# A change to a kernel

A Trainium2 kernel in raw Bass. Each change is traced through the code before it is run; then its result is given, and at the end why.

## The inputs

The reference program's inputs, by name, type and shape:

~~~text
L0_attn_x: float32 [2, 1024, 128]
L0_attn_ln_w: float32 [128]
L0_attn_ln_b: float32 [128]
L0_attn_qkv_w: float32 [384, 128]
L0_attn_qkv_b: float32 [384]
L0_attn_out_w: float32 [128, 128]
L0_attn_out_b: float32 [128]
L0_ffn_w_gate: float32 [352, 128]
L0_ffn_w_up: float32 [352, 128]
L0_ffn_w_down: float32 [128, 352]
L1_attn_gamma: float32 [1, 1, 128]
L1_attn_beta: float32 [1, 1, 128]
L1_attn_w_qkv: float32 [128, 384]
L1_attn_w_out: float32 [128, 128]
L1_attn_b_out: float32 [128]
L1_ffn_router_w: float32 [160, 128]
L1_ffn_expert_bias: float32 [160]
L1_ffn_w_gate: float32 [160, 64, 128]
L1_ffn_w_down: float32 [160, 128, 64]
L1_ffn_w_gate_shared: float32 [64, 128]
L1_ffn_w_down_shared: float32 [128, 64]
~~~

## The kernel

This version passes the check below. Parts that the changes do not touch are left out, as marked.

~~~python
import concourse.bass as bass
from concourse import mybir
from contextlib import ExitStack
F32 = mybir.dt.float32
F32R = mybir.dt.float32r
F16 = mybir.dt.float16
BF16 = mybir.dt.bfloat16
I32 = mybir.dt.int32
ALU = mybir.AluOpType
ACT = mybir.ActivationFunctionType
AX = mybir.AxisListType
P = 128
# ... lines 13 to 16 left out
):
    B, N, D = x.shape
    T = B * N
    NT = T // P
    NB = N // P
    GT = 4
    NG = NT // GT
    CH = 512
    NC = T // CH
    CB = N // CH
    H0, HD0 = 16, 8
    HG = 4
    NHG = H0 // HG
    NBH = B * NHG
    SCALE0 = float(HD0) ** 0.5
    I0 = w_gate.shape[0]
    FP, FA = 88, I0 // 88
    BLK = 16
# ... lines 35 to 39 left out
    NE, INTER, _ = e_gate.shape
# ... lines 41 to 47 left out
    with es:
        def sb(name, shape, dt, stack=es):
            return stack.enter_context(nc.sbuf_tensor(name, shape, dt))
        def sem(name):
            return es.enter_context(nc.semaphore(name))
        PS = es.enter_context(nc.psum_tensor("PS", [P, 8, 512], F32))
        def bank(k):
            return PS[:, k, :]
        ident = sb("ident", [P, P], F32)
        ident16 = sb("ident16", [P, P], F16)
        identb = sb("identb", [P, P], BF16)
        X = sb("X", [P, NT, D], F32)
        XN = sb("XN", [P, NT, D], F32)
        Hn = sb("Hn", [P, NT, D], F32)
        HT = sb("HT", [P, T], F32)
# ... lines 63 to 68 left out
        cols = sb("cols", [P, 4], F32)
        qkvb = sb("qkvb", [P, 3 * D], F32)
        outb = sb("outb", [P, D], F32)
# ... lines 72 to 75 left out
        rt_raw = sb("rt_raw", [80, 2, D], F32)
        shg_raw = sb("shg_raw", [INTER, D], F32)
        shd_raw = sb("shd_raw", [P, INTER], F32)
        rT = sb("rT", [P, NE], F32)
        shgT = sb("shgT", [P, INTER], F32)
        shdT = sb("shdT", [INTER, P], F32)
        ph0 = ExitStack()
        qkvT = sb("qkvT", [P, 3 * D], F32, ph0)
        ss = sb("ss", [P, 2, GT * 32], F32, ph0)
        rt = sb("rt", [P, 2, GT * 32], F32, ph0)
# ... lines 86 to 93 stand in the diff
        rden = sb("rden", [P, 2, GT * HG], F32, ph0)
        guT = sb("guT", [P, 2, I0], F32, ph0)
        qy = sb("qy", [P, GT * I0], F32, ph0)
# ... lines 97 to 110 stand in the diff
        OS = sb("OS", [P, 2, CH], F32, ph0)
        outT = sb("outT", [P, D], F32, ph0)
        AO = sb("AO", [P, B, NB, NHG, HG * HD0], F32, ph0)
        dnT = sb("dnT", [FP, FA, P], F32, ph0)
# ... lines 115 to 126 stand in the diff
        XL = sb("XL", [P, T], F32R, ph1)
        EK = sb("EK", [P, B, N], F32, ph1)
        EKt = sb("EKt", [P, NT, P], F32, ph1)
        Q1 = sb("Q1", [P, T], F32, ph1)
        V1 = sb("V1", [P, NT, P], F32, ph1)
        O1 = sb("O1", [P, T], F32, ph1)
# ... lines 133 to 151 left out
        wdL = sb("wdL", [P, 2, P], F32R, ph1)
        SI = sb("SI", [P, 2, CH], F32, ph1)
        HM = sb("HM", [P, 4, CH], F32, ph1)
        HH = sb("HH", [P, 4, CH], F32R, ph1)
        HLo = sb("HLo", [P, 4, CH], F32R, ph1)
        MT = sb("MT", [P, T], F32, ph1)
# ... lines 158 to 165 stand in the diff
            "k_pe km_dve ek_act q_pe q_act v_pe v_act ekT_pe ekT_act cx_pe cx_dve o1_pe o1_act "
            "sh_pe sh_act hmask_pool res_pool cws0 cws1 cwl00 cwl01 cwl10 cwl11 wgl0 wgl1 wdl0 wdl1 wg_pe wgh_act wgl_dve "
            "g_pe d_pe s_act m_dve hi_act lo_dve mt_act fo_pe fo_dve stored"
        ).split()
        S = {n: sem(n) for n in names}
        ld_x = [S[f"ld_x{g}"] for g in range(NG)]
        st_dma = [S["st0_dma"], S["st1_dma"]]
        cw_dram = nc.dram_tensor("combine_weights", [NE, T], F32).ap()
        block = es.enter_context(nc.Block())
        x_t = x.rearrange("b n d -> (b n) d").rearrange("(t p) d -> p t d", p=P)
        out_t = out.rearrange("b n d -> (b n) d").rearrange("(t p) d -> p t d", p=P)
        col = lambda a: a.rearrange("(d o) -> d o", o=1)
# ... lines 178 to 188 stand in the diff
            eng.dma_start(wd_raw[:, q, :].rearrange("p (e i) -> p e i", e=2),
                          one(ed_v, j, "o h e i -> (o h) e i")).then_inc(S[f"wdl{q}"], 16)
        def load_combine(eng, j, q, half):
            c = slice(HALF * half, HALF * half + HALF)
            for e in range(2):
                row = cw_dram[bass.ds(j * 2 + e, 1), c]
                eng.dma_start(CWB[INTER * e:INTER * e + INTER, q, half, :], row.broadcast_to([INTER, HALF]))\
                   .then_inc(S[f"cwl{q}{half}"], 16)
        def one(a, j, form):
# ... lines 198 to 203 stand in the diff
        @block.sync
        def _(sp):
            for g in range(NG):
                sp.dma_start(X[:, GT * g:GT * g + GT, :], x_t[:, GT * g:GT * g + GT, :]).then_inc(ld_x[g], 16)
            sp.dma_start(qkvw_raw[:, :, :], qkv_w.rearrange("(a p) h -> p a h", p=P)).then_inc(S["ld_attn"], 16)
            sp.dma_start(outw_raw[:, :], out_w).then_inc(S["ld_attn"], 16)
            for n, a in enumerate((ln_w, ln_b)):
                sp.dma_start(cols[:, n:n + 1], col(a)).then_inc(S["ld_attn"], 16)
            sp.dma_start(qkvb[:, :], qkv_b.partition_broadcast(P)).then_inc(S["ld_attn"], 16)
            sp.dma_start(outb[:, :], out_b.partition_broadcast(P)).then_inc(S["ld_attn"], 16)
            for n, a in enumerate((w_gate, w_up)):
                sp.dma_start(gu_raw[:, FA * n:FA * n + FA, :], a.rearrange("(a p) h -> p a h", p=FP))\
                  .then_inc(S["ld_ffn"], 16)
            sp.dma_start(dn_raw[:, :], w_down).then_inc(S["ld_ffn"], 16)
            for n, a in enumerate((gamma, beta)):
                sp.dma_start(cols[:, 2 + n:3 + n], a.rearrange("a b d -> d (a b)")).then_inc(S["ld_l1"], 16)
            sp.dma_start(outb1[:, :], b_out1.partition_broadcast(P)).then_inc(S["ld_l1"], 16)
            sp.dma_start(ebias[:, :], expert_bias.partition_broadcast(P)).then_inc(S["ld_l1"], 16)
            sp.dma_start(w1[:, :], w_qkv1).then_inc(S["ld_l1"], 16)
            sp.dma_start(wo1[:, :], w_out1).then_inc(S["ld_l1"], 16)
            sp.dma_start(rt_raw[:, :, :], router_w.rearrange("(a p) h -> p a h", p=80)).then_inc(S["ld_l1"], 16)
# ... lines 225 to 237 stand in the diff
                load_down(sp, q, q)
            for half in range(2):
                c = slice(HALF * half, HALF * half + HALF)
                sp.wait_ge(S["ct_act"], NT // 4 * (half + 1))
                sp.dma_start(cw_dram[0:P, c], CWT[:, 0, c]).then_inc(S[f"cws{half}"], 16)
                sp.dma_start(cw_dram[P:NE, c], CWT[0:NE2, 1, c]).then_inc(S[f"cws{half}"], 16)
            for half in range(2):
                sp.wait_ge(S[f"cws{half}"], 32)
# ... lines 246 to 258 left out
            for g in range(NG):
                sp.wait_ge(S["fo_dve"], g + 1)
                sp.dma_start(out_t[:, GT * g:GT * g + GT, :], X[:, GT * g:GT * g + GT, :]).then_inc(S["stored"], 16)
            sp.wait_ge(S["stored"], 16 * NG)
        @block.gpsimd
        def _(pool):
            nc.gpsimd.memset(ident[:, :], 0.0)
            pool.drain()
            nc.gpsimd.affine_select(out=ident[:, :], in_=ident[:, :], compare_op=ALU.not_equal, fill=1.0,
                                    base=0, pattern=[[-1, P]], channel_multiplier=1).then_inc(S["consts"], 1)
            nc.gpsimd.memset(KM[:, :, :, :], 0.0).then_inc(S["km_zero"], 1)
            nc.gpsimd.memset(VS[:, :, :, :, :], 0.0)
            pool.drain()
            nc.gpsimd.memset(VS[:, :, :, :, HD0:HD0 + 1], 1.0)
            def stage_v(n, s):
# ... lines 274 to 279 stand in the diff
                    last = nc.gpsimd.tensor_scalar(XN[:, t, :], X[:, t, :], mv[:, t, 0:1], ir[:, 0, t:t + 1],
# ... lines 281 to 289 stand in the diff
                    stage_v(i * 2 + (2 + s), s)
            pool.wait_ge(S["x1_dve"], NT)
            nc.gpsimd.memset(hmask[:, :], 0.0)
            pool.drain()
            for h in range(H1):
# ... lines 295 to 298 left out
            pool.wait_ge(S["ld_l1"], 16 * 9)
            pool.wait_ge(S["h_dve"], 2 * NG)
            nc.gpsimd.tensor_tensor(X[:, :, :], X[:, :, :], XN[:, :, :], ALU.add)
            pool.drain()
            nc.gpsimd.tensor_tensor(X[:, :, :], X[:, :, :], outb1[:, :].unsqueeze(1).broadcast_to([P, NT, D]),
                                    ALU.add).then_inc(S["res_pool"], 1)
        @block.scalar
        def _(act):
            def copy(dst, src):
                return nc.scalar.activation(dst, src, ACT.Copy)
            def roots(n, g):
# ... lines 310 to 354 stand in the diff
            act.wait_ge(S["fw_pe"], 2)
            copy(dnT[:, :, :], bank(2)[0:FP, :].rearrange("p (a n) -> p a n", a=FA)).then_inc(S["fw_act"], 1)
            act.wait_ge(S["w2T_pe"], 1)
# ... lines 358 to 364 stand in the diff
            for t in range(NT):
                act.wait_ge(S["gu_pe"], t + 1)
                if t >= 2:
# ... lines 368 to 381 stand in the diff
                copy(XH[:, CH * g:CH * g + CH], bank(2)).then_inc(S["xH_act"], 1)
                act.wait_ge(S["h1_pe"], g + 1)
                nc.scalar.activation(HT[:, CH * g:CH * g + CH], bank(3), ACT.Identity,
                                     bias=cols[:, 3:4], scale=cols[:, 2:3]).then_inc(S["h1_act"], 1)
            act.wait_ge(S["ld_l1"], 16 * 9)
            for t in range(NT):
# ... lines 388 to 391 left out
                copy(aoT[:, t % 2, :], bank(6 + t % 2)[:, 0:P]).then_inc(S["ffT_act"], 1)
# ... lines 393 to 403 left out
            def by_expert(r):
# ... lines 405 to 407 left out
                copy(CWT[0:NE2, 1, c], bank(7)[0:NE2, 2 * P:4 * P]).then_inc(S["ct_act"], 1)
            def q1(c, k):
                act.wait_ge(S["q_pe"], c + 1)
                copy(Q1[:, CH * c:CH * c + CH], bank(k)).then_inc(S["q_act"], 1)
            def v1(g, k):
                act.wait_ge(S["v_pe"], g + 1)
                copy(V1[:, GT * g:GT * g + GT, :], bank(k).rearrange("p (t n) -> p t n", t=GT)).then_inc(S["v_act"], 1)
            def exp_k(b):
                act.wait_ge(S["km_dve"], b + 1)
                nc.scalar.activation(EK[:, b, :], PS[:, 0:CB, :], ACT.Exp,
                                     bias=kmax[:, b:b + 1], accum_out=ksum[:, b:b + 1]).then_inc(S["ek_act"], 1)
# ... lines 419 to 422 left out
            def o1(c, k):
                act.wait_ge(S["o1_pe"], c + 1)
                copy(O1[:, CH * c:CH * c + CH], bank(k)).then_inc(S["o1_act"], 1)
            def shared(c):
# ... lines 427 to 429 left out
                nc.scalar.activation(SHS[:, c % 2, :], bank(4 + c % 2)[0:INTER, :], ACT.Silu).then_inc(S["sh_act"], 1)
# ... lines 431 to 474 left out
            def high(slot, count):
                act.wait_ge(S["m_dve"], count + 1)
                copy(HH[:, slot % 4, :], HM[:, slot % 4, :]).then_inc(S["hi_act"], 1)
# ... lines 478 to 496 left out
            for c in range(NC):
                act.wait_ge(S["d_pe"], 2 * NC * (NP // 2))
                copy(MT[:, CH * c:CH * c + CH], bank(c)).then_inc(S["mt_act"], 1)
        @block.vector
        def _(dve):
            TT, TS, STT = nc.vector.tensor_tensor, nc.vector.tensor_scalar, nc.vector.scalar_tensor_tensor
            def norm_stats(g):
# ... lines 504 to 511 left out
                TS(ve[:, 1, gs], mv[:, gs, 1], 1.0 + EPS, EPS * EPS, ALU.mult, ALU.add).then_inc(S["var_dve"], 1)
# ... lines 513 to 523 left out
            def norm_roots(n, g):
                gs = slice(GT * g, GT * g + GT)
                dve.wait_ge(S["sd_act"], NG * n + g + 1)
# ... lines 527 to 529 left out
            def quantise(dst, src, parts, blocks):
                y = qy[0:parts, 0:blocks * BLK].rearrange("p (b k) -> p b k", k=BLK)
                e = qe[0:parts, 0:blocks * BLK].rearrange("p (b k) -> p b k", k=BLK)
                s, inv = qs[0:parts, 0:blocks], qi[0:parts, 0:blocks]
                wide = [parts, blocks, BLK]
                nc.vector.tensor_reduce(s, src, AX.X, ALU.max, apply_absolute_value=True)
                dve.drain()
                TS(s, s, 1.0 / GRID_MAX, 1e-12, ALU.mult, ALU.max)
                dve.drain()
                nc.vector.reciprocal(inv, s)
                dve.drain()
                nc.vector.tensor_scalar_mul(inv, inv, TIE_DOWN)
                dve.drain()
                TT(y, src, inv.unsqueeze(2).broadcast_to(wide), ALU.mult)
                dve.drain()
                TS(e.bitcast(I32), y.bitcast(I32), 0x7F800000, None, ALU.bitwise_and)
                dve.drain()
                nc.vector.tensor_scalar_max(e, e, 1.0)
                dve.drain()
                yf, ef = qy[0:parts, 0:blocks * BLK], qe[0:parts, 0:blocks * BLK]
                STT(yf, ef, MAGIC, yf, ALU.mult, ALU.add)
                dve.drain()
                STT(yf, ef, -MAGIC, yf, ALU.mult, ALU.add)
                dve.drain()
                return TT(dst, y, s.unsqueeze(2).broadcast_to(wide), ALU.mult)
            dve.sem_inc(S["oc_dve"], 2)
            dve.sem_inc(S["ao_dve"], 2)
# ... lines 557 to 559 left out
            for g in range(NG + 1):
# ... lines 561 to 563 left out
                if g >= 1:
                    norm_roots(0, g - 1)
                    for t in range(GT * g - GT, GT * g):
                        last = norm(Hn, 1, t)
                        if t == GT * g - GT:
                            last.then_inc(S["r1_dve"], 1)
                    last.then_inc(S["h_dve"], 1)
            def heads(g):
                for j in range(GT):
                    t = GT * g + j
                    b, k = t // NB, t % NB
                    dve.wait_ge(S["qkv_pe"], t + 1)
                    src = bank(4 + t % 2)
                    TT(QK[:, g % 2, 32 * j:32 * j + 32, :].rearrange("p h d -> p (h d)"), src[:, 0:2 * D],
                       qkvb[:, 0:2 * D], ALU.add)
# ... lines 579 to 589 stand in the diff
                dve.wait_ge(S["rt_act"], g + 1)
                qk = QK[:, g % 2, :, :]
# ... lines 592 to 653 stand in the diff
            def norms(tiles):
                for t in tiles:
                    norm(XN, 0, t)
                    last = norm(Hn, 1, t)
                if t % GT == GT - 1:
                    last.then_inc(S["h_dve"], 1)
            def x_low(g):
                dve.wait_ge(S["xH_act"], g + 1)
                c = slice(CH * g, CH * g + CH)
                TT(XL[:, c], bank(2), XH[:, c].bitcast(F32), ALU.subtract).then_inc(S["xL_dve"], 1)
            dve.wait_ge(S["hT_pe"], NG)
# ... lines 665 to 680 left out
            def logits(r):
# ... lines 682 to 684 left out
                src = bank(4 + r % 2)[:, 0:2 * NE].rearrange("p (t e) -> p t e", t=2)
# ... lines 686 to 707 left out
            def k_max(b):
                dve.wait_ge(S["k_pe"], CB * (b + 1))
# ... lines 710 to 746 left out
            def weigh(slot, count, loaded):
                q, half, c = slot // NC % 2, slot // 2 % 2, slot % 2
                dve.wait_ge(S["s_act"], count + 1)
                if c == 0:
                    dve.wait_ge(S[f"cwl{q}{half}"], loaded)
# ... lines 752 to 778 left out
            for g in range(NG):
                dve.wait_ge(S["fo_pe"], g + 1)
                xs = X[:, GT * g:GT * g + GT, :]
                TT(xs, xs, bank(4 + g).rearrange("p (t n) -> p t n", t=GT), ALU.add).then_inc(S["fo_dve"], 1)
        @block.tensor
        def _(pe):
            MM, TR = nc.tensor.matmul, nc.tensor.transpose
            pe.wait_ge(S["consts"], 1)
            pe.wait_ge(S["ld_attn"], 96)
            for a in range(3):
                last = TR(bank(0)[:, P * a:P * a + P], qkvw_raw[:, a, :], ident[:, :])
            last.then_inc(S["wT_pe"], 1)
            TR(bank(1)[:, 0:P], outw_raw[:, :], ident[:, :]).then_inc(S["wT_pe"], 1)
            for g in range(NG):
                pe.wait_ge(S["h_dve"], g + 1)
                if g >= 2:
                    pe.wait_ge(S["hT_act"], g - 1)
                for j in range(GT):
                    last = TR(bank(2 + g % 2)[:, P * j:P * j + P], Hn[:, GT * g + j, :], ident[:, :])
                last.then_inc(S["hT_pe"], 1)
            pe.wait_ge(S["wT_act"], 2)
            def qkv(g):
                pe.wait_ge(S["hT_act"], g + 1)
                for j in range(GT):
                    t = GT * g + j
                    if t >= 2:
                        pe.wait_ge(S["qkv_dve"], t - 1)
# ... lines 806 to 817 stand in the diff
                        q = Q4[:, g % 2, j, hs, :, :].rearrange("p c s d -> p (c s d)")
                        k = K4[:, g % 2, j, hs, :, :].rearrange("p c s d -> p (c s d)")
# ... lines 820 to 867 stand in the diff
                if u % UNITS == 0:
                    pe.wait_ge(st_dma[s], i * STAGE + STAGE)
                for h in range(2):
                    last = MM(PS[:, 2 * (u % 2) + h, :], KM[:, s, 2 * pair + h, P * k:P * k + P],
                              QS[:, s, CH * c:CH * c + CH], start=True, stop=True)
                last.then_inc(S["qk_pe"], 1)
            def values(i, k, half):
                s, gi, kk = k // KSTEPS, k // NB, k % NB
                if half == 0:
                    pe.wait_ge(S["exp_act"], i * (2 * UNITS) + (2 * k + 4))
                    if k % KSTEPS == 0:
                        pe.wait_ge(S["vs_pool"], i * 2 + (s + 1))
                    if kk == 0:
                        pe.wait_ge(S["oc_dve"], i * (2 * CB) + (gi + 1))
                cs = slice(256 * half, 256 * half + 256)
                for c in range(HG):
                    e = E[:, (2 * k + c // 2) % NE_SLOTS, :].rearrange("p (h q) -> p h q", h=2)
                    last = MM(PS[32 * c:32 * c + 32, 4 + gi % 2, cs], VS[:, s, kk, c, :], e[:, c % 2, cs],
                              start=(kk == 0 and half == 0), stop=(kk == NB - 1), skip_group_check=True)
                if half == 1:
                    last.then_inc(S["av_pe"], 1)
            def out_T(i, gi):
                pe.wait_ge(S["oc_dve"], i * (2 * CB) + (gi + 3))
                pe.wait_ge(S["ao_dve"], i * (2 * CB) + (gi + 1))
                for j in range(GT):
# ... lines 893 to 908 stand in the diff
                if t >= 2:
                    pe.wait_ge(S["ffT_act"], t - 1)
                for a in range(FA):
                    TR(bank(4 + t % 2)[0:FP, P * a:P * a + P], HF[:, t, FP * a:FP * a + FP], ident[:, :])
                b, k = t // NB, t % NB
                TR(bank(6 + t % 2)[:, 0:P], AO[:, b, k, :, :].rearrange("p n w -> p (n w)"), ident[:, :])\
# ... lines 915 to 923 left out
            def x_T(g):
                pe.wait_ge(S["h_dve"], NG + g + 1)
# ... lines 926 to 969 left out
            def q_T(c, k):
                MM(bank(k), w1[:, 0:D], HT[:, CH * c:CH * c + CH], start=True, stop=True).then_inc(S["q_pe"], 1)
# ... lines 972 to 1063 left out
            def gate(slot, count, q):
# ... lines 1065 to 1070 left out
                MM(o, wgL[:, q, :], XH[:, c], start=False, stop=True).then_inc(S["g_pe"], 1)
# ... lines 1072 to 1138 left out
~~~

## The check

Each version is built for the chip and then run in the instruction-level simulator with its race detector on. The run must end, and the outputs must be finite and agree with the reference within bounds. A version can fail by a data race, a semaphore race, a deadlock, NaN or inf, wrong values, a read of memory that it has not written, or a refusal by the build. The simulator fills memory that was never written with NaN and refuses most reads of bytes that still belong to an earlier tile. The race detector takes semaphore waits and drains, with what follows from them, as order. Queue order serves between TensorE's matmuls and transposes, except in the row-tile case below; on another engine it does not order a compute instruction's write after an earlier compute instruction's read, whatever the distance. It also counts as data races, when nothing orders them, two engines on one PSUM bank and 32-partition quadrant, reads included; two matmuls from different row tiles of one tiling mode into one bank and quadrant; and two Pool instructions in which different Q7 cores both read or both write the same 16 partitions, the cores being counted from each operand's start partition. A wait on an engine's compute instruction covers its earlier compute instructions. Most reads of SBUF or PSUM bytes last written under another tensor's name are refused, padding included.

## Change 1, to the kernel above

~~~diff
--- before.py
+++ after.py
@@ -86,8 +86,8 @@
         rn = sb("rn", [P, 2, GT * 32], F32, ph0)
         rw = sb("rw", [P, GT * 32], F32, ph0)
         V = sb("V", [P, NBH, NB, HG * HD0], F32, ph0)
-        QT = sb("QT", [P, NBH, N], F16, ph0)
-        KT = sb("KT", [P, NBH, N], F16, ph0)
+        QT = sb("QT", [P, NHG, N], F16, ph0)
+        KT = sb("KT", [P, NHG, N], F16, ph0)
         QS = sb("QS", [P, 2, N], F16, ph0)
         KM = sb("KM", [P, 2, HG, N], F16, ph0)
         VS = sb("VS", [P, 2, NB, HG, 32], F32, ph0)
@@ -97,14 +97,13 @@
         qe = sb("qe", [P, GT * I0], F32, ph0)
         qs = sb("qs", [P, 128], F32, ph0)
         qi = sb("qi", [P, 128], F32, ph0)
+        K4 = sb("K4", [P, 2, GT, H0, 4, HD0], F16, ph0)
+        gu_raw = sb("gu_raw", [FP, 2 * FA, D], F32, ph0)
+        dn_raw = sb("dn_raw", [P, I0], F32, ph0)
+        Gs = sb("Gs", [P, 2, I0], F32, ph0)
         pre = ExitStack()
         qkvw_raw = sb("qkvw_raw", [P, 3, D], F32, pre)
         outw_raw = sb("outw_raw", [P, D], F32, pre)
-        Q4 = sb("Q4", [P, 2, GT, H0, 4, HD0], F16, pre)
-        K4 = sb("K4", [P, 2, GT, H0, 4, HD0], F16, pre)
-        gu_raw = sb("gu_raw", [FP, 2 * FA, D], F32, pre)
-        dn_raw = sb("dn_raw", [P, I0], F32, pre)
-        Gs = sb("Gs", [P, 2, I0], F32, pre)
         pre.close()
         NE_SLOTS = 8
         E = sb("E", [P, NE_SLOTS, 1024], F32, ph0)
@@ -115,12 +114,14 @@
         pre = ExitStack()
         QK = sb("QK", [P, 2, GT * 32, HD0], F32, pre)
         HL = sb("HL", [P, 2, GT, 2, H0, 2, HD0], F16, pre)
+        Q4 = sb("Q4", [P, 2, GT, H0, 4, HD0], F16, pre)
         pre.close()
         HF = sb("HF", [P, NT, I0], F32, ph0)
         hT = sb("hT", [FP, 2, FA, P], F32, ph0)
         aoT = sb("aoT", [P, 2, P], F32, ph0)
         ph0.close()
         XQ, XQT = Hn, HT
+        SQ = [a[:, 0:GT * 32 * HD0].rearrange("p (h d) -> p h d", d=HD0) for a in (qy, qe)]
         ph1 = ExitStack()
         XT = sb("XT", [P, T], F32, ph1)
         XH = sb("XH", [P, T], F32R, ph1)
@@ -158,8 +159,8 @@
         ph1.close()
         names = (
             "ld_x0 ld_x1 ld_x2 ld_x3 ld_attn ld_ffn ld_l1 consts "
-            "wT_pe wT_act var_dve sd_act r1_dve xn_pool h_dve hT_pe hT_act qkv_pe qkv_dve ss_dve rt_act qkn_dve k4_act "
-            "qkT_pe qkT_act fw_dve fw_pe fw_act xq_dve xqT_pe xqT_act gu_pe silu_act hf_dve hq_dve "
+            "wT_pe wT_act var_dve sd_act r1_dve xn_pool h_dve hT_pe hT_act qkv_pe qkv_dve ss_dve rt_act qkn_dve k4_act k4_dve sq_act "
+            "qkT_pe qkT_act qkT_dve fw_dve fw_pe fw_act xq_dve xqT_pe xqT_act gu_pe silu_act hf_dve hq_dve "
             "st0_dma st1_dma vs_pool qk_pe exp_act av_pe oc_dve oT_pe ao_dve km_zero "
             "ffT_pe ffT_act ff_pe x1_dve "
             "w2T_pe w2T_act xT_pe xT_act xH_act xL_dve h1_pe h1_act rt_pe lg_dve pr_act cp_dve ct_pe ct_act "
@@ -178,11 +179,10 @@
         eg_v = e_gate.rearrange("(j e) i h -> j (e i) h", e=2)
         ed_v = e_down.rearrange("(j e) h i -> j h e i", e=2)
         def stage_loads(eng, n, s, ready):
-            eng.dma_start(QS[:, s, :], QT[:, bass.ds(n, 1), :].rearrange("p o n -> p (o n)")).then_inc(ready, 16)
+            eng.dma_start(QS[:, s, :], QT[:, n, :]).then_inc(ready, 16)
             for c in range(HG):
                 r = slice(32 * c, 32 * c + 32)
-                eng.dma_start(KM[r, s, c, :], KT[r, bass.ds(n, 1), :].rearrange("p o n -> p (o n)"))\
-                   .then_inc(ready, 16)
+                eng.dma_start(KM[r, s, c, :], KT[r, n, :]).then_inc(ready, 16)
         def load_gate(eng, j, q):
             eng.dma_start(wg_raw[:, q, :], one(eg_v, j, "o p h -> (o p) h")).then_inc(S[f"wgl{q}"], 16)
         def load_down(eng, j, q):
@@ -198,6 +198,11 @@
             return a[bass.ds(j, 1)].rearrange(form)
         AHEAD = 4
         STEPS = 2 * NC
+        def by_act(t):
+            return min(t, GT) + max(t - GT + 1, 0) // 2
+        def by_dve(t):
+            return t - by_act(t)
+        PAIRS = NHG // 2
         STAGE = 16 * (1 + HG)
         UNITS = 2 * NB * CB
         KSTEPS = NB * CB
@@ -225,13 +230,14 @@
             sp.dma_start(shg_raw[:, :], sh_gate).then_inc(S["ld_l1"], 16)
             sp.dma_start(shd_raw[:, :], sh_down).then_inc(S["ld_l1"], 16)
             sp.wait_ge(S["km_zero"], 1)
-            sp.wait_ge(S["qkT_act"], NT)
-            for s in range(2):
-                stage_loads(sp, s, s, st_dma[s])
-            with sp.Fori(0, NBH // 2 - 1) as i:
-                for s in range(2):
-                    sp.wait_ge(S["qk_pe"], i * (2 * UNITS) + UNITS * (s + 1))
-                    stage_loads(sp, i * 2 + (2 + s), s, st_dma[s])
+            for n in range(NBH):
+                b, s, turn = n // NHG, n % 2, n // 2
+                if n % NHG == 0:
+                    sp.wait_ge(S["qkT_act"], by_act(NB * (b + 1)))
+                    sp.wait_ge(S["qkT_dve"], by_dve(NB * (b + 1)))
+                if n >= 2:
+                    sp.wait_ge(S["qk_pe"], 2 * UNITS * (turn - 1) + UNITS * (s + 1))
+                stage_loads(sp, n % NHG, s, st_dma[s])
             sp.wait_ge(S["x1_dve"], NT)
             for q in range(2):
                 load_gate(sp, q, q)
@@ -274,6 +280,11 @@
                 nc.gpsimd.tensor_copy(
                     VS[:, s, :, :, 0:HD0],
                     V[:, bass.ds(n, 1), :, :].rearrange("p o k (c d) -> p (o k) c d", c=HG)).then_inc(S["vs_pool"], 1)
+            pool.wait_ge(S["qkv_dve"], NB)
+            pool.drain()
+            for s in range(2):
+                stage_v(s, s)
+            pool.drain()
             for g in range(NG):
                 pool.wait_ge(S["r1_dve"], g + 1)
                 for t in range(GT * g, GT * g + GT):
@@ -281,9 +292,6 @@
                                                    ALU.subtract, ALU.mult)
                 last.then_inc(S["xn_pool"], 1)
             pool.wait_ge(S["qkv_dve"], NT)
-            pool.drain()
-            for s in range(2):
-                stage_v(s, s)
             with pool.Fori(0, NBH // 2 - 1) as i:
                 for s in range(2):
                     pool.wait_ge(S["av_pe"], i * (2 * KSTEPS) + (KSTEPS * (s + 1) + 4))
@@ -310,45 +318,73 @@
                 act.wait_ge(S["var_dve"], NG * n + g + 1)
                 gs = slice(GT * g, GT * g + GT)
                 nc.scalar.activation(sd[:, :, gs], ve[:, :, gs], ACT.Sqrt).then_inc(S["sd_act"], 1)
-            for g in range(NG):
-                roots(0, g)
+            def h_T(g):
+                act.wait_ge(S["hT_pe"], g + 1)
+                nc.scalar.activation(HT[:, CH * g:CH * g + CH], bank(2 + g % 2), ACT.Identity,
+                                     bias=cols[:, 1:2], scale=cols[:, 0:1]).then_inc(S["hT_act"], 1)
+            roots(0, 0)
+            roots(0, 1)
             act.wait_ge(S["wT_pe"], 1)
             copy(qkvT[:, :], bank(0)[:, 0:3 * D]).then_inc(S["wT_act"], 1)
             act.wait_ge(S["wT_pe"], 2)
             copy(outT[:, :], bank(1)[:, 0:D]).then_inc(S["wT_act"], 1)
             act.wait_ge(S["ld_attn"], 96)
-            for g in range(NG):
-                act.wait_ge(S["hT_pe"], g + 1)
-                nc.scalar.activation(HT[:, CH * g:CH * g + CH], bank(2 + g % 2), ACT.Identity,
-                                     bias=cols[:, 1:2], scale=cols[:, 0:1]).then_inc(S["hT_act"], 1)
+            roots(0, 2)
+            h_T(0)
+            roots(0, 3)
+            for g in range(1, NG):
+                h_T(g)
+            def squares(g):
+                act.wait_ge(S["qkv_dve"], GT * (g + 1))
+                nc.scalar.activation(SQ[g % 2], QK[:, g % 2, :, :], ACT.Square).then_inc(S["sq_act"], 1)
             def head_roots(g):
                 act.wait_ge(S["ss_dve"], g + 1)
                 nc.scalar.activation(rt[:, g % 2, :], ss[:, g % 2, :], ACT.Sqrt).then_inc(S["rt_act"], 1)
-            def head_rows(g):
+            def q_rows(g):
                 act.wait_ge(S["qkn_dve"], g + 1)
-                if g >= 2:
-                    act.wait_ge(S["qkT_pe"], GT * (g - 1))
                 for j in range(GT):
                     src = HL[:, g % 2, j, 0, :, :, :].rearrange("p h s d -> p h (s d)")
-                    copy(Q4[:, g % 2, j, :, :, :].rearrange("p h (u s) d -> p h u (s d)", u=2),
-                         src.unsqueeze(2).broadcast_to([P, H0, 2, 2 * HD0]))
+                    last = copy(Q4[:, g % 2, j, :, :, :].rearrange("p h (u s) d -> p h u (s d)", u=2),
+                                src.unsqueeze(2).broadcast_to([P, H0, 2, 2 * HD0]))
+                return last
+            def k_rows(g):
+                for j in range(GT):
                     for part in range(2):
                         src = HL[:, g % 2, j, 1, :, part, :].unsqueeze(2).broadcast_to([P, H0, 2, HD0])
                         last = copy(K4[:, g % 2, j, :, 2 * part:2 * part + 2, :], src)
-                last.then_inc(S["k4_act"], 1)
+                return last
             def head_T(g):
-                for t in range(GT * g, GT * g + GT):
-                    b, k = t // NB, t % NB
+                for t in range(GT * g, GT * g + GT, 1 if g == 0 else 2):
+                    k = t % NB
                     act.wait_ge(S["qkT_pe"], t + 1)
                     src = bank(6 + t % 2).bitcast(F16).rearrange("p (w n t) -> p w n t", w=2, n=NHG)
-                    copy(QT[:, NHG * b:NHG * b + NHG, P * k:P * k + P], src[:, 0, :, :])
-                    copy(KT[:, NHG * b:NHG * b + NHG, P * k:P * k + P], src[:, 1, :, :]).then_inc(S["qkT_act"], 1)
-            for g in range(NG + 1):
-                if g < NG:
-                    head_roots(g)
-                if g >= 1:
-                    head_rows(g - 1)
-                    head_T(g - 1)
+                    copy(KT[:, :, P * k:P * k + P], src[:, 1, :, :])
+                    copy(QT[:, :, P * k:P * k + P], src[:, 0, :, :]).then_inc(S["qkT_act"], 1)
+            def exponentials(b):
+                with act.Fori(PAIRS * b, PAIRS * b + PAIRS) as i:
+                    for u in range(2 * UNITS):
+                        if u % 2 == 0:
+                            act.wait_ge(S["av_pe"], i * (2 * KSTEPS) + (u // 2 + 1))
+                        act.wait_ge(S["qk_pe"], i * (2 * UNITS) + (u + 1))
+                        nc.scalar.activation(E[:, u % NE_SLOTS, :], PS[:, 2 * (u % 2):2 * (u % 2) + 2, :], ACT.Exp,
+                                             scale=SCALE0).then_inc(S["exp_act"], 1)
+            squares(0)
+            squares(1)
+            head_roots(0)
+            head_roots(1)
+            q_rows(0)
+            k_rows(0).then_inc(S["k4_act"], 1)
+            head_T(0)
+            q_rows(1).then_inc(S["k4_act"], 1)
+            head_T(1)
+            for g in (2, 3):
+                squares(g)
+            for g in (2, 3):
+                head_roots(g)
+            act.sem_inc(S["exp_act"], 2)
+            exponentials(0)
+            for g in (2, 3):
+                head_T(g)
             act.wait_ge(S["fw_pe"], 1)
             copy(guT[:, 0, :], bank(0)[:, 0:I0])
             copy(guT[:, 1, :], bank(1)[:, 0:I0]).then_inc(S["fw_act"], 1)
@@ -358,7 +394,6 @@
             copy(rT[:, :], bank(0)[:, 0:NE])
             copy(shgT[:, :], bank(0)[:, NE:NE + INTER])
             copy(shdT[:, :], bank(0)[0:INTER, 256:256 + P]).then_inc(S["w2T_act"], 1)
-            act.wait_ge(S["qkv_pe"], NT)
             for g in range(NG):
                 act.wait_ge(S["xqT_pe"], g + 1)
                 copy(XQT[:, CH * g:CH * g + CH], bank(3)).then_inc(S["xqT_act"], 1)
@@ -368,14 +403,7 @@
                     act.wait_ge(S["hf_dve"], t - 1)
                 nc.scalar.activation(Gs[:, t % 2, :], bank(4 + 2 * (t % 2))[:, 0:I0], ACT.Silu)\
                   .then_inc(S["silu_act"], 1)
-            act.sem_inc(S["exp_act"], 2)
-            with act.Fori(0, NBH // 2) as i:
-                for u in range(2 * UNITS):
-                    if u % 2 == 0:
-                        act.wait_ge(S["av_pe"], i * (2 * KSTEPS) + (u // 2 + 1))
-                    act.wait_ge(S["qk_pe"], i * (2 * UNITS) + (u + 1))
-                    nc.scalar.activation(E[:, u % NE_SLOTS, :], PS[:, 2 * (u % 2):2 * (u % 2) + 2, :], ACT.Exp,
-                                         scale=SCALE0).then_inc(S["exp_act"], 1)
+            exponentials(1)
             def x_T(g):
                 act.wait_ge(S["xT_pe"], g + 1)
                 copy(XT[:, CH * g:CH * g + CH], bank(2))
@@ -579,11 +607,9 @@
                     TT(V[:, NHG * b:NHG * b + NHG, k, :], src[:, 2 * D:3 * D].rearrange("p (n w) -> p n w", n=NHG),
                        qkvb[:, 2 * D:3 * D].rearrange("p (n w) -> p n w", n=NHG), ALU.add)\
                         .then_inc(S["qkv_dve"], 1)
-                dve.drain()
-                SQ = qy[:, 0:GT * 32 * HD0].rearrange("p (h d) -> p h d", d=HD0)
-                TT(SQ, QK[:, g % 2, :, :], QK[:, g % 2, :, :], ALU.mult)
-                dve.drain()
-                nc.vector.tensor_reduce(ss[:, g % 2, :], SQ, AX.X, ALU.add)
+            def square_sums(g):
+                dve.wait_ge(S["sq_act"], g + 1)
+                nc.vector.tensor_reduce(ss[:, g % 2, :], SQ[g % 2], AX.X, ALU.add)
                 dve.drain()
                 nc.vector.tensor_scalar_max(ss[:, g % 2, :], ss[:, g % 2, :], 1e-24).then_inc(S["ss_dve"], 1)
             def split_heads(g):
@@ -592,62 +618,112 @@
                 inverse_root(rn[:, g % 2, :], rt[:, g % 2, :], ss[:, g % 2, :], rw[:, :])
                 TT(qk, qk, rn[:, g % 2, :].unsqueeze(2).broadcast_to([P, GT * 32, HD0]), ALU.mult)
                 dve.drain()
-                if g >= 2:
-                    dve.wait_ge(S["k4_act"], g - 1)
                 hl = HL[:, g % 2, :, :, :, :, :].rearrange("p t w h s d -> p (t w h) s d")
                 nc.vector.tensor_copy(hl[:, :, 0, :], qk)
                 dve.drain()
                 TT(hl[:, :, 1, :], qk, hl[:, :, 0, :], ALU.subtract).then_inc(S["qkn_dve"], 1)
-            dve.wait_ge(S["ld_attn"], 96)
-            for g in range(NG + 1):
-                if g < NG:
-                    heads(g)
-                if g >= 1:
-                    split_heads(g - 1)
-            dve.wait_ge(S["ld_ffn"], 48)
-            gu = gu_raw[:, :, :].rearrange("p a (b k) -> p (a b) k", k=BLK)
-            quantise(gu, gu, FP, 2 * FA * D // BLK).then_inc(S["fw_dve"], 1)
-            dve.drain()
-            dn = dn_raw[:, :].rearrange("p (b k) -> p b k", k=BLK)
-            quantise(dn, dn, P, I0 // BLK).then_inc(S["fw_dve"], 1)
-            dve.drain()
-            dve.wait_ge(S["hT_pe"], NG)
-            dve.wait_ge(S["xn_pool"], NG)
-            for g in range(NG):
-                v = [a[:, GT * g:GT * g + GT, :].rearrange("p t (b k) -> p (t b) k", k=BLK) for a in (XQ, XN)]
-                quantise(v[0], v[1], P, GT * D // BLK).then_inc(S["xq_dve"], 1)
-                dve.drain()
-            for t in range(NT):
-                dve.wait_ge(S["silu_act"], t + 1)
-                TT(HF[:, t, :], Gs[:, t % 2, :], bank(5 + 2 * (t % 2))[:, 0:I0], ALU.mult).then_inc(S["hf_dve"], 1)
-            dve.drain()
-            for g in range(NG):
-                v = HF[:, GT * g:GT * g + GT, :].rearrange("p t (b k) -> p (t b) k", k=BLK)
-                quantise(v, v, P, GT * I0 // BLK).then_inc(S["hq_dve"], 1)
-                dve.drain()
-            TT(X[:, :, :], X[:, :, :], XN[:, :, :], ALU.add)
-            dve.drain()
-            TT(X[:, :, :], X[:, :, :], outb[:, :].unsqueeze(1).broadcast_to([P, NT, D]), ALU.add)
+                dve.drain()
+            def k_rows(g):
+                for j in range(GT):
+                    for part in range(2):
+                        src = HL[:, g % 2, j, 1, :, part, :].unsqueeze(2).broadcast_to([P, H0, 2, HD0])
+                        last = nc.vector.tensor_copy(K4[:, g % 2, j, :, 2 * part:2 * part + 2, :], src)
+                last.then_inc(S["k4_dve"], 1)
+            def q_rows(g):
+                for j in range(GT):
+                    src = HL[:, g % 2, j, 0, :, :, :].rearrange("p h s d -> p h (s d)")
+                    nc.vector.tensor_copy(Q4[:, g % 2, j, :, :, :].rearrange("p h (u s) d -> p h u (s d)", u=2),
+                                          src.unsqueeze(2).broadcast_to([P, H0, 2, 2 * HD0]))
+            def head_T(g):
+                for t in range(GT * g + 1, GT * g + GT, 2):
+                    k = t % NB
+                    dve.wait_ge(S["qkT_pe"], t + 1)
+                    src = bank(6 + t % 2).bitcast(F16).rearrange("p (w n t) -> p w n t", w=2, n=NHG)
+                    nc.vector.tensor_copy(KT[:, :, P * k:P * k + P], src[:, 1, :, :])
+                    nc.vector.tensor_copy(QT[:, :, P * k:P * k + P], src[:, 0, :, :]).then_inc(S["qkT_dve"], 1)
             def divide(i, gi):
                 n, c = gi // CB, gi % CB
+                b, n = (2 * i + n) // NHG, (2 * i + n) % NHG
                 dve.wait_ge(S["oT_pe"], i * (2 * CB) + (gi + 3))
                 src = bank(6 + gi % 2).rearrange("p (t c w) -> p (t c) w", t=GT, c=HG)
                 nc.vector.reciprocal(rden[:, gi % 2, :], src[:, :, HD0])
                 dve.drain()
-                dst = AO[:, bass.ds(i // (NHG // 2), 1), GT * c:GT * c + GT, bass.ds(i % (NHG // 2) * 2 + n, 1), :]\
-                    .rearrange("p b t o (c d) -> p (b t) (o c) d", c=HG)
+                dst = AO[:, b, GT * c:GT * c + GT, n, :].rearrange("p t (c d) -> p t c d", c=HG)
                 src = src.rearrange("p (t c) w -> p t c w", c=HG)
                 rd = rden[:, gi % 2, :].rearrange("p (t c) -> p t c", c=HG)
                 TT(dst, src[:, :, :, 0:HD0], rd.unsqueeze(3).broadcast_to([P, GT, HG, HD0]),
                    ALU.mult).then_inc(S["ao_dve"], 1)
-            with dve.Fori(0, NBH // 2) as i:
-                for gi in range(2 * CB):
-                    dve.wait_ge(S["av_pe"], i * (2 * KSTEPS) + (NB * (gi + 1) + 4))
-                    dve.wait_ge(S["oT_pe"], i * (2 * CB) + (gi + 1))
-                    nc.vector.tensor_copy(OS[:, gi % 2, :], bank(4 + gi % 2)).then_inc(S["oc_dve"], 1)
-                    if gi >= 1:
-                        divide(i, gi - 1)
-                divide(i, 2 * CB - 1)
+            def output(m):
+                i, gi = m // (2 * CB), m % (2 * CB)
+                dve.wait_ge(S["av_pe"], i * (2 * KSTEPS) + (NB * (gi + 1) + 4))
+                dve.wait_ge(S["oT_pe"], i * (2 * CB) + (gi + 1))
+                nc.vector.tensor_copy(OS[:, gi % 2, :], bank(4 + gi % 2)).then_inc(S["oc_dve"], 1)
+                if gi >= 1:
+                    divide(i, gi - 1)
+                if gi == 2 * CB - 1:
+                    divide(i, gi)
+            def quantise_weights():
+                dve.wait_ge(S["ld_ffn"], 48)
+                gu = gu_raw[:, :, :].rearrange("p a (b k) -> p (a b) k", k=BLK)
+                quantise(gu, gu, FP, 2 * FA * D // BLK).then_inc(S["fw_dve"], 1)
+                dve.drain()
+                dn = dn_raw[:, :].rearrange("p (b k) -> p b k", k=BLK)
+                quantise(dn, dn, P, I0 // BLK).then_inc(S["fw_dve"], 1)
+                dve.drain()
+            def quantise_x(g):
+                dve.wait_ge(S["hT_pe"], NG)
+                dve.wait_ge(S["xn_pool"], g + 1)
+                v = [a[:, GT * g:GT * g + GT, :].rearrange("p t (b k) -> p (t b) k", k=BLK) for a in (XQ, XN)]
+                quantise(v[0], v[1], P, GT * D // BLK).then_inc(S["xq_dve"], 1)
+                dve.drain()
+            def quantise_hidden(g):
+                dve.drain()
+                v = HF[:, GT * g:GT * g + GT, :].rearrange("p t (b k) -> p (t b) k", k=BLK)
+                quantise(v, v, P, GT * I0 // BLK).then_inc(S["hq_dve"], 1)
+            def residual():
+                dve.drain()
+                TT(X[:, :, :], X[:, :, :], XN[:, :, :], ALU.add)
+                dve.drain()
+                TT(X[:, :, :], X[:, :, :], outb[:, :].unsqueeze(1).broadcast_to([P, NT, D]), ALU.add)
+            def second_heads(g):
+                split_heads(g)
+                q_rows(g)
+                k_rows(g)
+            dve.wait_ge(S["ld_attn"], 96)
+            heads(0)
+            heads(1)
+            square_sums(0)
+            square_sums(1)
+            split_heads(0)
+            split_heads(1)
+            k_rows(1)
+            heads(2)
+            head_T(1)
+            heads(3)
+            square_sums(2)
+            square_sums(3)
+            second_heads(2)
+            output(0)
+            second_heads(3)
+            output(1)
+            quantise_weights()
+            output(2)
+            for g in range(NG):
+                quantise_x(g)
+                output(3 + g)
+            for m in range(3 + NG, 2 * CB * PAIRS):
+                output(m)
+            head_T(2)
+            head_T(3)
+            for t in range(NT):
+                dve.wait_ge(S["silu_act"], t + 1)
+                TT(HF[:, t, :], Gs[:, t % 2, :], bank(5 + 2 * (t % 2))[:, 0:I0], ALU.mult).then_inc(S["hf_dve"], 1)
+            for g in range(NG):
+                quantise_hidden(g)
+                output(2 * CB * PAIRS + g)
+            residual()
+            for m in range(2 * CB * PAIRS + NG, 4 * CB * PAIRS):
+                output(m)
             def x1(t):
                 dve.wait_ge(S["ff_pe"], t + 1)
                 TT(X[:, t, :], X[:, t, :], bank(t % 2)[:, 0:D], ALU.add).then_inc(S["x1_dve"], 1)
@@ -806,12 +882,16 @@
                     MM(bank(4 + t % 2)[:, 0:3 * D], HT[:, P * t:P * t + P], qkvT[:, :], start=True, stop=True)\
                         .then_inc(S["qkv_pe"], 1)
             def heads_T(g):
-                pe.wait_ge(S["qkn_dve"], g + 1)
-                pe.wait_ge(S["k4_act"], g + 1)
+                if g < 2:
+                    pe.wait_ge(S["k4_act"], g + 1)
+                if g >= 1:
+                    pe.wait_ge(S["k4_dve"], g)
                 for j in range(GT):
                     t = GT * g + j
-                    if t >= 2:
-                        pe.wait_ge(S["qkT_act"], t - 1)
+                    if t >= 2 and (t < GT + 2 or t % 2 == 0):
+                        pe.wait_ge(S["qkT_act"], by_act(t - 1))
+                    elif t >= 2:
+                        pe.wait_ge(S["qkT_dve"], by_dve(t - 1))
                     dst = bank(6 + t % 2).bitcast(F16)
                     for n in range(NHG):
                         hs = slice(HG * n, HG * n + HG)
@@ -820,48 +900,6 @@
                         TR(dst[:, P * n:P * n + P], q, ident16[:, :])
                         last = TR(dst[:, P * (NHG + n):P * (NHG + n + 1)], k, ident16[:, :])
                     last.then_inc(S["qkT_pe"], 1)
-            for g in range(NG + 1):
-                if g < NG:
-                    qkv(g)
-                if g >= 1:
-                    heads_T(g - 1)
-            pe.wait_ge(S["fw_dve"], 1)
-            for w in range(2):
-                for a in range(FA):
-                    last = TR(bank(w)[:, FP * a:FP * a + FP], gu_raw[:, FA * w + a, :], ident[0:FP, 0:FP])
-            last.then_inc(S["fw_pe"], 1)
-            pe.wait_ge(S["fw_dve"], 2)
-            pe.wait_ge(S["hT_act"], NG)
-            for a in range(FA):
-                last = TR(bank(2)[0:FP, P * a:P * a + P], dn_raw[:, FP * a:FP * a + FP], ident[:, :])
-            last.then_inc(S["fw_pe"], 1)
-            pe.wait_ge(S["ld_l1"], 16 * 9)
-            pe.wait_ge(S["fw_act"], 1)
-            for a in range(2):
-                TR(bank(0)[:, 80 * a:80 * a + 80], rt_raw[:, a, :], ident[0:80, 0:80])
-            TR(bank(0)[:, NE:NE + INTER], shg_raw[:, :], ident[0:INTER, 0:INTER])
-            TR(bank(0)[0:INTER, 256:256 + P], shd_raw[:, :], ident[:, :]).then_inc(S["w2T_pe"], 1)
-            for g in range(NG):
-                pe.wait_ge(S["xq_dve"], g + 1)
-                if g >= 1:
-                    pe.wait_ge(S["xqT_act"], g)
-                for j in range(GT):
-                    last = TR(bank(3)[:, P * j:P * j + P], XQ[:, GT * g + j, :], ident[:, :])
-                last.then_inc(S["xqT_pe"], 1)
-            pe.wait_ge(S["fw_act"], 2)
-            pe.wait_ge(S["xqT_act"], NG)
-            pe.wait_ge(S["qkT_act"], NT)
-            for t in range(NT):
-                if t >= 2:
-                    pe.wait_ge(S["hf_dve"], t - 1)
-                for w in range(2):
-                    last = MM(bank(4 + 2 * (t % 2) + w)[:, 0:I0], XQT[:, P * t:P * t + P], guT[:, w, :],
-                              start=True, stop=True)
-                last.then_inc(S["gu_pe"], 1)
-            pe.wait_ge(S["w2T_act"], 1)
-            pe.wait_ge(S["hf_dve"], NT)
-            pe.sem_inc(S["av_pe"], 4)
-            pe.sem_inc(S["oT_pe"], 2)
             def scores(i, u):
                 s, c, k, pair = u // UNITS, u // (2 * NB) % CB, u // 2 % NB, u % 2
                 pe.wait_ge(S["exp_act"], i * (2 * UNITS) + (u + 1))
@@ -893,16 +931,70 @@
                     last = TR(bank(6 + gi % 2)[:, P * j:P * j + P], OS[:, gi % 2, P * j:P * j + P], ident[:, :])
                 last.then_inc(S["oT_pe"], 1)
             LAG = 2
-            with pe.Fori(0, NBH // 2) as i:
-                for k in range(2 * KSTEPS + LAG):
-                    for half in range(2):
-                        if k < 2 * KSTEPS:
-                            scores(i, 2 * k + half)
-                        if k >= LAG:
-                            values(i, k - LAG, half)
-                    if k % NB == LAG + 1 and k > NB:
-                        out_T(i, k // NB - 1)
-                out_T(i, 2 * CB - 1)
+            def attention(b):
+                with pe.Fori(PAIRS * b, PAIRS * b + PAIRS) as i:
+                    for k in range(2 * KSTEPS + LAG):
+                        for half in range(2):
+                            if k < 2 * KSTEPS:
+                                scores(i, 2 * k + half)
+                            if k >= LAG:
+                                values(i, k - LAG, half)
+                        if k % NB == LAG + 1 and k > NB:
+                            out_T(i, k // NB - 1)
+                    out_T(i, 2 * CB - 1)
+            qkv(0)
+            qkv(1)
+            heads_T(0)
+            qkv(2)
+            heads_T(1)
+            qkv(3)
+            pe.wait_ge(S["qkT_act"], by_act(NB))
+            pe.wait_ge(S["qkT_dve"], by_dve(NB))
+            pe.wait_ge(S["qkv_dve"], NT)
+            pe.sem_inc(S["av_pe"], 4)
+            pe.sem_inc(S["oT_pe"], 2)
+            attention(0)
+            pe.wait_ge(S["exp_act"], 2 * UNITS * PAIRS + 2)
+            pe.wait_ge(S["ao_dve"], 2 * CB * PAIRS + 2)
+            heads_T(2)
+            heads_T(3)
+            pe.wait_ge(S["fw_dve"], 1)
+            for w in range(2):
+                for a in range(FA):
+                    last = TR(bank(w)[:, FP * a:FP * a + FP], gu_raw[:, FA * w + a, :], ident[0:FP, 0:FP])
+            last.then_inc(S["fw_pe"], 1)
+            pe.wait_ge(S["fw_dve"], 2)
+            pe.wait_ge(S["hT_act"], NG)
+            for a in range(FA):
+                last = TR(bank(2)[0:FP, P * a:P * a + P], dn_raw[:, FP * a:FP * a + FP], ident[:, :])
+            last.then_inc(S["fw_pe"], 1)
+            pe.wait_ge(S["ld_l1"], 16 * 9)
+            pe.wait_ge(S["fw_act"], 1)
+            for a in range(2):
+                TR(bank(0)[:, 80 * a:80 * a + 80], rt_raw[:, a, :], ident[0:80, 0:80])
+            TR(bank(0)[:, NE:NE + INTER], shg_raw[:, :], ident[0:INTER, 0:INTER])
+            TR(bank(0)[0:INTER, 256:256 + P], shd_raw[:, :], ident[:, :]).then_inc(S["w2T_pe"], 1)
+            for g in range(NG):
+                pe.wait_ge(S["xq_dve"], g + 1)
+                if g >= 1:
+                    pe.wait_ge(S["xqT_act"], g)
+                for j in range(GT):
+                    last = TR(bank(3)[:, P * j:P * j + P], XQ[:, GT * g + j, :], ident[:, :])
+                last.then_inc(S["xqT_pe"], 1)
+            pe.wait_ge(S["fw_act"], 2)
+            pe.wait_ge(S["xqT_act"], NG)
+            pe.wait_ge(S["qkT_act"], by_act(NT))
+            pe.wait_ge(S["qkT_dve"], by_dve(NT))
+            for t in range(NT):
+                if t >= 2:
+                    pe.wait_ge(S["hf_dve"], t - 1)
+                for w in range(2):
+                    last = MM(bank(4 + 2 * (t % 2) + w)[:, 0:I0], XQT[:, P * t:P * t + P], guT[:, w, :],
+                              start=True, stop=True)
+                last.then_inc(S["gu_pe"], 1)
+            pe.wait_ge(S["w2T_act"], 1)
+            pe.wait_ge(S["hf_dve"], NT)
+            attention(1)
             pe.wait_ge(S["hq_dve"], NG)
             pe.wait_ge(S["ao_dve"], 2 * CB * (NBH // 2) + 2)
             def ff_T(t):
~~~

### Trace

1. Hunks in order.
   - QT and KT shrink from NBH to NHG slots (one batch).
   - K4, gu_raw, dn_raw and Gs leave the space under E. Q4 moves under HF, beside QK and HL. SQ views qy and qe.
   - Semaphores k4_dve, sq_act and qkT_dve are new. `by_act` and `by_dve` are counting helpers.
   - SP staging is unrolled over n = 0..7. Pool stages V for n = 0, 1 before the XN norms.
   - ScalarE: roots interleaved, squares, rows split with VectorE, exponentials in two halves; the qkv_pe wait is removed.
   - VectorE: heads, squares, rows, `output(m)` and quantising interleaved.
   - TensorE: attention(0), then heads_T(2), heads_T(3) and the FFN front, then attention(1).

2. Constants: B=2, NT=16, NB=8, NG=4, CB=2, NHG=4, NBH=8, UNITS=32, KSTEPS=16, PAIRS=2, STAGE=80. The form `p (a n)` on a 512-column bank with n = 128 gives FA=4, so I0=352.

3. Space. ph0 gains K4 8192 + gu_raw 4096 + dn_raw 1408 + Gs 2816 = 16512 bytes and loses 2·4·1024·2 = 16384, net +128. The old raw set (26752) already fitted under E (32768). QK+HL+Q4 = 24576 fits under HF+hT+aoT = 27648. Growth is 128 bytes.

4. Do the helpers count tiles properly? ScalarE evacuates tiles 0-3, then 4, 6, 8...; VectorE 5, 7, 9....
   - by_act(5)=5, by_act(7)=6, by_act(8)=6, by_dve(8)=2, by_act(16)=10, by_dve(16)=6.
   - In heads_T, t=4 waits by_act(3)=3, t=5 waits by_act(4)=4, t=6 waits by_act(5)=5 (tile 4), t=7 waits by_dve(6)=1 (tile 5), t=8 waits 6 (tile 6), t=9 waits 2 (tile 7).
   - Each is the tile that last held the bank. Even tiles use bank 6 and odd bank 7, so from t=4 the two readers never share a bank.

5. Do QT/KT for batch 1 overwrite bytes a DMA still reads? Writers wait `qkT_pe` ≥ t+1 with t ≥ 8. TensorE reaches heads_T(2) only after attention(0), whose scores wait `st_dma` to 80 and 160 on both slots. Those full counts mean loads n = 0..3 landed. SP at n=4 waits 10 and 6, and qk_pe 64+32=96 for the slot; n=7 needs 64·2+64=192. All reachable, each with one incrementing engine.

6. Are Q4/K4/HL reused too early? VectorE's second_heads(2) writes HL[0], Q4[0] and K4[0]. Before it, `head_T(1)` waits qkT_pe 6 and 8, so heads_T(0) and heads_T(1) have read everything. Those had waited k4_act 1 and 2, so ScalarE's HL reads are also over. VectorE's own `k_rows(1)` read of HL[1] precedes drains in the square sums and in split_heads(2). Reads of Q4 wait k4_dve 2 and 3, incremented after q_rows and k_rows.

7. QK[0] is rewritten by heads(2). ScalarE's squares(0) read is covered by `dve.wait_ge(S["sq_act"], g + 1)`. VectorE's split_heads(0) read would not be ordered by its queue; the added closing `dve.drain()` in split_heads orders it. SQ[0]=qy is overwritten by squares(2) after head_roots(0) saw ss_dve 1, which follows the reduce. SQ takes 1024 of 1408 columns. rt[0], ss[0] and rw pass through the same waits and drains.

8. Start-up deadlock?
   - VectorE heads(2) needs qkv_pe 9, hence heads_T(0), hence k4_act 1 and ScalarE's head_T(0); these need split_heads(0), already issued.
   - VectorE head_T(1) needs heads_T(1): k4_dve 1 from k_rows(1) precedes heads(2), and k4_act 2 comes from q_rows(1).
   - head_roots(2) and (3) precede exponentials(0), so rt_act 3 and 4 arrive for second_heads.
   - Pool waits qkv_dve 8 before XN; the printed path to heads(1) uses Hn, not XN. The hidden lines of the norm loop cannot be checked.
   - Early ScalarE: roots(0,3) after h_T(0) is satisfiable, since h_dve 1 needs only sd_act 1.

9. PSUM entering attention(0): banks 0-1 are free by wT_act 2, banks 2-3 by hT_act 4 inside qkv(3), banks 4-5 by qkv_dve 16, banks 6-7 by qkT_act 6 and qkT_dve 2. exp_act starts at 2, av_pe at 4. At u=0, scores want 1; at u=2, 3, meaning exp 0 is done.

10. Leaving it: exp_act 64·2+2=130 counts all 128 exponentials plus the seed; ao_dve 8+2=10 counts eight divides. That frees banks 0-7. Entering attention(1): w2T_act frees bank 0, fw_act banks 1 and 2, xqT_act 4 bank 3, hf_dve 16 banks 4-7. The ScalarE read of bank 4 or 6 is covered because hf follows silu_act. For i=2 the first score wants 129, already met, so those waits must carry the order, and they do.

11. Output count: 0, 1, 2, then 3..6 with quantise_x, then 7; later 8..11 with quantise_hidden and 12..15. Sixteen in all. Output 4 (i=1, gi=0) wants av_pe 32+12 and oT_pe 5. rden alternates with a drain in every divide. For i=2, n=0, `b, n` becomes 1, 0; dst and sources are [P,4,4,8].

12. The removed wait `act.wait_ge(S["qkv_pe"], NT)` guarded HT against the XQT copies. The copies still wait xqT_pe, issued by TensorE after every qkv matmul. The Trainium skill's TensorE page says matmuls complete in program order, and the check counts a wait as covering earlier instructions.

13. HF over Q4: bytes 16384-24576 hold Q4, read last by heads_T(3). HF writes wait silu_act, after gu_pe, after those transposes. E over qkvw_raw follows wT_pe. K4 and gu_raw no longer lie under E, which is now live early.

14. Quantise scratch: second_heads' drains separate square_sums from qy writes; quantise_hidden and residual open with drains. XN is guarded by xn_pool g+1, Hn by hT_pe 4. residual runs after all four xn_pool waits; later divides drain before x1.

15. Pool: stage_v(0), (1) write columns 0:8 after the zero memset's drain. V for n = 0, 1 is complete at qkv_dve 8. VS reuse waits av_pe 20 and 36. VectorE's fp16 PSUM reads into SBUF are legal, as are its broadcast copies.

16. No fault found. The riskiest access is second_heads(2) rewriting Q4/K4/HL slot 0, closed by `dve.wait_ge(S["qkT_pe"], t + 1)` in head_T(1). The residue is in unseen lines and 128 bytes of space. The forecast is a pass.

Verdict before the run: it passes the check (chance of passing: 85 in 100).

### Result

The version passed the check.

## Why change 1 passed

A near version failed with a data race:

~~~text
PsumBankConflict: PSUM bank conflict (core 0): Activation READ(PS) and the earlier DVE READ(PS) both use PSUM bank 6, partitions 0-31, and nothing orders them: the earlier instruction is DVE instruction #131 and engine Activation is only synchronized with DVE instructions through #126.
Prior Instruction I-1724 : DVE TensorCopy wait:S[qkT_pe]>=5 out=[dt.float16@KT_set+512:[[4096, 128], [1024, 4], [1, 128]]] in=[dt.float16@PS_set+6656:[[8192, 128], [1, 512]]]  update:S[qkT_dve]++1
[cut]
~~~

From that version to this one (the hunks that bear on the fault; 3 others are left out):

~~~diff
--- before.py
+++ after.py
@@ -199,4 +199,8 @@
         AHEAD = 4
         STEPS = 2 * NC
+        def by_act(t):
+            return min(t, GT) + max(t - GT + 1, 0) // 2
+        def by_dve(t):
+            return t - by_act(t)
         PAIRS = NHG // 2
         STAGE = 16 * (1 + HG)
@@ -350,11 +354,10 @@
                         last = copy(K4[:, g % 2, j, :, 2 * part:2 * part + 2, :], src)
                 return last
-            def head_T(g, both):
-                for t in range(GT * g, GT * g + GT):
+            def head_T(g):
+                for t in range(GT * g, GT * g + GT, 1 if g == 0 else 2):
                     k = t % NB
                     act.wait_ge(S["qkT_pe"], t + 1)
                     src = bank(6 + t % 2).bitcast(F16).rearrange("p (w n t) -> p w n t", w=2, n=NHG)
-                    if both:
-                        copy(KT[:, :, P * k:P * k + P], src[:, 1, :, :])
+                    copy(KT[:, :, P * k:P * k + P], src[:, 1, :, :])
                     copy(QT[:, :, P * k:P * k + P], src[:, 0, :, :]).then_inc(S["qkT_act"], 1)
             def exponentials(b):
@@ -372,7 +375,7 @@
             q_rows(0)
             k_rows(0).then_inc(S["k4_act"], 1)
-            head_T(0, True)
+            head_T(0)
             q_rows(1).then_inc(S["k4_act"], 1)
-            head_T(1, False)
+            head_T(1)
             for g in (2, 3):
                 squares(g)
@@ -382,5 +385,5 @@
             exponentials(0)
             for g in (2, 3):
-                head_T(g, False)
+                head_T(g)
             act.wait_ge(S["fw_pe"], 1)
             copy(guT[:, 0, :], bank(0)[:, 0:I0])
@@ -633,9 +636,10 @@
                                           src.unsqueeze(2).broadcast_to([P, H0, 2, 2 * HD0]))
             def head_T(g):
-                for t in range(GT * g, GT * g + GT):
+                for t in range(GT * g + 1, GT * g + GT, 2):
                     k = t % NB
                     dve.wait_ge(S["qkT_pe"], t + 1)
                     src = bank(6 + t % 2).bitcast(F16).rearrange("p (w n t) -> p w n t", w=2, n=NHG)
-                    nc.vector.tensor_copy(KT[:, :, P * k:P * k + P], src[:, 1, :, :]).then_inc(S["qkT_dve"], 1)
+                    nc.vector.tensor_copy(KT[:, :, P * k:P * k + P], src[:, 1, :, :])
+                    nc.vector.tensor_copy(QT[:, :, P * k:P * k + P], src[:, 0, :, :]).then_inc(S["qkT_dve"], 1)
             def divide(i, gi):
                 n, c = gi // CB, gi % CB
@@ -885,8 +889,8 @@
                 for j in range(GT):
                     t = GT * g + j
-                    if t >= 2:
-                        pe.wait_ge(S["qkT_act"], t - 1)
-                    if t - 2 >= GT:
-                        pe.wait_ge(S["qkT_dve"], t - 1 - GT)
+                    if t >= 2 and (t < GT + 2 or t % 2 == 0):
+                        pe.wait_ge(S["qkT_act"], by_act(t - 1))
+                    elif t >= 2:
+                        pe.wait_ge(S["qkT_dve"], by_dve(t - 1))
                     dst = bank(6 + t % 2).bitcast(F16)
                     for n in range(NHG):
~~~

The easiest break was evacuating transposed tiles from banks 6 and 7 with two engines. The deciding rule is in the check, in the message and on the Trainium skill's PSUM page: two engines on one bank and quadrant need order, reads included.

In the near version, from tile 4 on, VectorE copied the KT half and ScalarE the QT half of the same bank. Both waited only on `qkT_pe`, so nothing ordered them. The message names bank 6, partitions 0-31, and a DVE TensorCopy into KT waiting `S[qkT_pe]>=5`, which is tile 4. ScalarE was synchronised with DVE only through #126, while that read was #131. The Activation instruction is cut off; ScalarE's QT copy of tile 4 is likely.

Now ScalarE steps `1 if g == 0 else 2` and VectorE `range(GT * g + 1, GT * g + GT, 2)`: from tile 4 on, even tiles, bank 6, are ScalarE's; odd tiles, bank 7, VectorE's. Each engine copies both halves.

The handover on bank 7 from ScalarE (tile 3) to VectorE (tile 5) goes through TensorE: tile 5's transposes wait `by_act(4)` = 4, and VectorE waits `qkT_pe` 6. The divides' reads of both banks are fenced by `ao_dve` 10 before `heads_T(2)`.

The trace in hindsight. The forecast was right. Step 4 decided it: it listed which engine evacuates which tile and stated that the two readers never share a bank from t=4. Recounted: `by_act` of 3, 4, 5, 7, 8, 16 gives 3, 4, 5, 6, 6, 10, and `by_dve` of 7, 8, 16 gives 1, 2, 6. Step 3 counts only the growth of 128 bytes, so the full total stayed open, and step 8 left the hidden norm loop open; the pass settles both for the build and the simulator, a chip being not run.

To carry over. When evacuation of a PSUM bank is split between two engines, check that they never read the same bank and quadrant unordered; a shared wait on the producing TensorE instruction does not order the two readers, so order one reader after the other or, as here, give whole banks to each, and recount the waits for reuse.
